# Start-up and first-steps reordering: earlier second sequence, first reciprocal root on VectorE, weight-generation pipeline one step later

A Trainium2 kernel in raw Bass, reviewed for correctness before it was run.

## The reference

~~~python
import numpy as np
import jax
import jax.numpy as jnp
def _softmax(x, axis=-1):
    return jax.nn.softmax(x, axis=axis)
def _gelu(x):
    return jax.nn.gelu(x, approximate=True)
def _silu(x):
    return jax.nn.silu(x)
def _sigmoid(x):
    return jax.nn.sigmoid(x)
def _layernorm(x, axis=-1, eps=1e-05):
    m = jnp.mean(x, axis=axis, keepdims=True)
    v = jnp.var(x, axis=axis, keepdims=True)
    return (x - m) / jnp.sqrt(v + eps)
def _scatter_add(tgt, idx, src, axis=0):
    return tgt.at[idx].add(src)
def _segment_sum(src, seg, n):
    return jax.ops.segment_sum(src, seg, n)
kernel_name = 'mk_cond_seq_d2_seqx_r4_045e4b'
def setup_inputs(seed: int=0):
    np.random.seed(seed)
    _w = jnp.asarray
    def _rec_inputs():
        import jax
        import jax.numpy as jnp
        _rk = jax.random.key(seed)
        x = -0.0003929 + 0.9999 * jax.random.normal(jax.random.fold_in(_rk, 1), (32, 256, 256), jnp.float32)
        _lenS = 256 - jax.random.randint(jax.random.fold_in(_rk, 7), (32,), 0, max(1, 256 // 4) + 1, jnp.int32)
        _lenS2 = 256 - jax.random.randint(jax.random.fold_in(_rk, 8), (32,), 0, max(1, 256 // 4) + 1, jnp.int32)
        cond_256 = -0.0209273 + 1.04763 * jax.random.normal(jax.random.fold_in(_rk, 11), (32, 64), jnp.float32)
        return (x, cond_256)
    x, cond_256 = _rec_inputs()
    def _L0_cond_setup():
        import jax, jax.numpy as jnp
        import numpy as np
        EPS = 1e-06
        def act_quant(x):
            scale = 127.0 / jnp.clip(jnp.max(jnp.abs(x), axis=-1, keepdims=True), 1e-05, None)
            return jnp.clip(jnp.round(x * scale), -128.0, 127.0) / scale
        def weight_quant(w):
            scale = 1.0 / jnp.clip(jnp.mean(jnp.abs(w)), 1e-05, None)
            return jnp.clip(jnp.round(w * scale), -1.0, 1.0) / scale
        key = jax.random.key(seed)
        k0, k1, k2, k3, k4 = jax.random.split(key, 5)
        B, S, D, FF, C = (4, 1024, 256, 1024, 64)
        return {'x': jax.random.normal(k0, (B, S, D), jnp.float32), 'cond': jax.random.normal(k1, (B, C), jnp.float32), 'norm_w': jax.random.normal(k2, (D, C), jnp.float32) * 0.02, 'up_w': jax.random.normal(k3, (2 * FF, D), jnp.float32) * 0.02, 'down_w': jax.random.normal(k4, (D, FF), jnp.float32) * 0.02}
    _L0_cond_all = _L0_cond_setup()
    _L0_cond_in = {k: v for k, v in _L0_cond_all.items() if k in ('norm_w', 'up_w', 'down_w')}
    del _L0_cond_all
    def _L1_cond_setup():
        import jax, jax.numpy as jnp
        import numpy as np
        DIM = 256
        BN = 128
        H = 64
        DELTA_SCALE = 0.1
        key = jax.random.key(seed)
        ks = jax.random.split(key, 10)
        B, L = (16, 512)
        def init(k, shape, fan_in):
            bound = 1.0 / np.sqrt(fan_in)
            return jax.random.uniform(k, shape, jnp.float32, -bound, bound)
        return {'x': jax.random.normal(ks[0], (B, L, DIM), jnp.float32), 'h_lang': jax.random.normal(ks[1], (B, H), jnp.float32), 'Wd': init(ks[2], (BN, DIM), DIM), 'bd': init(ks[3], (BN,), DIM), 'Wu': init(ks[4], (DIM, BN), BN), 'bu': init(ks[5], (DIM,), BN), 'Wdd': init(ks[6], (BN * DIM, H), H), 'bdd': init(ks[7], (BN * DIM,), H), 'Wdu': init(ks[8], (DIM * BN, H), H), 'bdu': init(ks[9], (DIM * BN,), H)}
    _L1_cond_all = _L1_cond_setup()
    _L1_cond_in = {k: v for k, v in _L1_cond_all.items() if k in ('Wd', 'bd', 'Wu', 'bu', 'Wdd', 'bdd', 'Wdu', 'bdu')}
    del _L1_cond_all
    return {'x': x, 'cond_256': cond_256, 'L0_cond_norm_w': _L0_cond_in['norm_w'], 'L0_cond_up_w': _L0_cond_in['up_w'], 'L0_cond_down_w': _L0_cond_in['down_w'], 'L1_cond_Wd': _L1_cond_in['Wd'], 'L1_cond_bd': _L1_cond_in['bd'], 'L1_cond_Wu': _L1_cond_in['Wu'], 'L1_cond_bu': _L1_cond_in['bu'], 'L1_cond_Wdd': _L1_cond_in['Wdd'], 'L1_cond_bdd': _L1_cond_in['bdd'], 'L1_cond_Wdu': _L1_cond_in['Wdu'], 'L1_cond_bdu': _L1_cond_in['bdu']}
def reference(x, cond_256, L0_cond_norm_w, L0_cond_up_w, L0_cond_down_w, L1_cond_Wd, L1_cond_bd, L1_cond_Wu, L1_cond_bu, L1_cond_Wdd, L1_cond_bdd, L1_cond_Wdu, L1_cond_bdu):
    import jax
    import jax.numpy as jnp
    def _L0_cond_ref(x, cond, norm_w, up_w, down_w):
        import jax, jax.numpy as jnp
        import numpy as np
        EPS = 1e-06
        def act_quant(x):
            scale = 127.0 / jnp.clip(jnp.max(jnp.abs(x), axis=-1, keepdims=True), 1e-05, None)
            return jnp.clip(jnp.round(x * scale), -128.0, 127.0) / scale
        def weight_quant(w):
            scale = 1.0 / jnp.clip(jnp.mean(jnp.abs(w)), 1e-05, None)
            return jnp.clip(jnp.round(w * scale), -1.0, 1.0) / scale
        scale = cond @ norm_w.T + 1.0
        ms = jnp.mean(x * x, axis=-1, keepdims=True)
        h = x * (scale[:, None, :] * jax.lax.rsqrt(ms + EPS))
        u = h @ up_w.T
        val, gate = jnp.split(u, 2, axis=-1)
        h = val * jax.nn.gelu(gate, approximate=False)
        hq = h + jax.lax.stop_gradient(act_quant(h) - h)
        wq = down_w + jax.lax.stop_gradient(weight_quant(down_w) - down_w)
        y = hq @ wq.T
        return y + x
    def _L1_cond_ref(x, h_lang, Wd, bd, Wu, bu, Wdd, bdd, Wdu, bdu):
        import jax, jax.numpy as jnp
        import numpy as np
        DIM = 256
        BN = 128
        H = 64
        DELTA_SCALE = 0.1
        B, L, D = x.shape
        dWd = ((h_lang @ Wdd.T + bdd) * DELTA_SCALE).reshape(B, BN, D)
        dWu = ((h_lang @ Wdu.T + bdu) * DELTA_SCALE).reshape(B, D, BN)
        Wd_b = Wd + dWd
        Wu_b = Wu + dWu
        down = jax.nn.relu(jnp.einsum('bld,bnd->bln', x, Wd_b) + bd)
        up = jnp.einsum('bln,bdn->bld', down, Wu_b) + bu
        return x + up
    x = _L0_cond_ref(x, cond_256, L0_cond_norm_w, L0_cond_up_w, L0_cond_down_w)
    x = _L1_cond_ref(x, cond_256, L1_cond_Wd, L1_cond_bd, L1_cond_Wu, L1_cond_bu, L1_cond_Wdd, L1_cond_bdd, L1_cond_Wdu, L1_cond_bdu)
    return x
_drawn_inputs = setup_inputs
def setup_inputs(seed=0):
    import zlib
    import numpy as np
    out = dict(_drawn_inputs(seed))
    spreads = {}
    factors = {'L0_cond_norm_w': 8.0, 'L1_cond_bd': 3.18}
    for name, (base, spread) in spreads.items():
        noise = np.random.default_rng([zlib.crc32(name.encode()), seed]).standard_normal(out[name].shape)
        drawn = base * np.exp(spread * noise) if base else spread * noise
        out[name] = jnp.asarray(drawn.astype(out[name].dtype))
    for name, factor in factors.items():
        out[name] = (out[name] * factor).astype(out[name].dtype)
    return out
~~~

## The kernel before

This version passed the check below.

Parts that the change does not touch are left out, as marked.

~~~python
from contextlib import ExitStack
import concourse.bass as bass
from concourse import mybir
F32 = mybir.dt.float32
F16 = mybir.dt.float16
BF16 = mybir.dt.bfloat16
I32 = mybir.dt.int32
ALU = mybir.AluOpType
ACT = mybir.ActivationFunctionType
AX = mybir.AxisListType
P = 128
B, S, D = 32, 256, 256
C = 64
FF = 1024
BN = 128
TPB = S // P
NT = B * TPB
KD = D // P
JF = FF // P
NC = FF // 512
DELTA_SCALE = 0.1
RMS_EPS = 1e-6
QUANT_EPS = 1e-5
QMAX = 127.0
ROUND = 1.5 * 2.0 ** 23
RSQRT_GUESS = float(0x5F3759DF)
GCH = 16
BCH = 8
CHUNK = GCH * P
NGC = P // GCH
NBK = P // BCH
NGEN = 2 * NGC
GENERATED = 2 * NGEN
POOL_COLS = 1152
POOL_PIECES = 4
U_SCALE = 256.0
W_SCALE = 256.0
C_SCALE = 16.0
A_SCALE = 256.0
XT_SLOTS = 2
XN_SLOTS = 4
QT_SLOTS = 3
AM_SLOTS = 8
X1_SLOTS = 20
X1N_SLOTS = 4
X1T_SLOTS = 3
AD_SLOTS = 3
OUT_SLOTS = 3
N_SMALL = 6
N_NEWTON = 11
IDLE_FIRST = 8
IDLE_SECOND = 12
LAST_T = NT - 1
LAST_B = B - 1
LAST_ORDER = (1, 0)
HALF = FF // 2
PIECE = HALF // 2
DOWN = 3
def adapter_step(b):
    return max(2 * b + 7, NGEN + 4 + (4 * b + 2) // 3)
ADAPT = [adapter_step(b) for b in range(B)]
def adapter_splits(s):
    return [b for b in range(B) if (min(ADAPT[b] - 2, NT - 4 + b - (B - 4)) if b < LAST_B else NT - 2) == s]
def scales(s):
    return [b for b in range(1, B) if max(2 * b - 2, 1) == s]
def chunk(s, lag):
    return [s - 1 - lag] if 0 <= s - 1 - lag < NGEN else []
def sequences(s, lead):
    return [b for b in range(B) if ADAPT[b] - lead == s]
def outputs(s):
    return sequences(s, -1)
def split_tiles(s):
    return [t for t in range(NT) if max(ADAPT[t // TPB] - 4 + t % TPB, t + DOWN) == s]
def after(engine, semaphore, count):
    if count > 0:
        engine.wait_ge(semaphore, count)
def build(nc, xT, xn, condT, norm_wT, up_wT, down_wT, WdT, bd, WuT, bu, WddT, bddT, WduT, bduT, out):
    with ExitStack() as ctx:
        def sb(name, shape, dt):
            return ctx.enter_context(nc.sbuf_tensor(name, shape, dt))
        def sem(name):
            return ctx.enter_context(nc.semaphore(name))
        ones = sb("ones", [P, P], F32)
        zero = sb("zero", [P, 1], F32)
        threehalf = sb("threehalf", [P, TPB], F32)
# ... lines 86 to 133 left out
        bank = [ctx.enter_context(nc.psum_tensor(f"bank{i}", [P, 512], F32)) for i in range(8)]
# ... lines 135 to 160 left out
        up_ready = sem("up_ready")
        absum_ready = sem("absum_ready")
        absum_full = sem("absum_full")
        tern_ready = sem("tern_ready")
        base_ready = sem("base_ready")
        w_scaled = sem("w_scaled")
        w_hi_p = sem("w_hi_p")
        w_hi_v = sem("w_hi_v")
        w_lo_v = sem("w_lo_v")
        w_lo_p = sem("w_lo_p")
        gen_full = sem("gen_full")
        gen_done = sem("gen_done")
        xs_hi_done = sem("xs_hi_done")
        xs_done = sem("xs_done")
        sq_done = sem("sq_done")
        ms_done = sem("ms_done")
        guess_done = sem("guess_done")
        newton = sem("newton")
        rms_done = sem("rms_done")
        u_full = sem("u_full")
        gelu_done = sem("gelu_done")
        hid_done = sem("hid_done")
        amax_done = sem("amax_done")
        amax127_done = sem("amax127_done")
        qscale_done = sem("qscale_done")
        deq_done = sem("deq_done")
        q_done = sem("q_done")
# ... lines 188 to 235 left out
        def _(sp):
            def load_x(b):
                after(sp, xs_done, b - XT_SLOTS + 1)
                sp.dma_start(xT_s[:, b % XT_SLOTS], xT[b]).then_inc(ld_xT[b % XT_SLOTS], 16)
                after(sp, x1_done, (b - XN_SLOTS + 1) * TPB)
                sp.dma_start(xn_s[:, b % XN_SLOTS], xn[b]).then_inc(ld_xn[b % XN_SLOTS], 16)
            def load_chunk(q):
                after(sp, w_lo_v, q - 1)
                after(sp, w_lo_p, q - 1)
                src, at = (WddT, q) if q < NGC else (WduT, q - NGC)
                sp.dma_start(stage[:, q % 2, :], src[:, at * CHUNK:(at + 1) * CHUNK]).then_inc(ld_stage[q % 2], 16)
            def transpose_q(t):
                sp.wait_ge(qn_done, t + 1)
                after(sp, y_full, t - QT_SLOTS + 1)
                sp.sem_inc(turn)
                sp.dma_start(qT[:, t % QT_SLOTS], qn[:, t % 2], transpose=True).then_inc(qT_done[t % QT_SLOTS], 16)
            def transpose_x1(t):
                if t < LAST_T - 3:
                    sp.wait_ge(x1_lo_done, t + 1)
                else:
                    sp.wait_ge(x1_hi_done, t + 1)
                    sp.wait_ge(low60_done, 1)
                after(sp, mid_full, t // TPB - X1T_SLOTS + 1)
                sp.sem_inc(turn)
                sp.dma_start(x1T[:, t // TPB % X1T_SLOTS, :, t % TPB], x1n[:, t % X1N_SLOTS].rearrange("p h d -> p (h d)"),
                             transpose=True).then_inc(x1T_done[t % X1N_SLOTS], 16)
            def store(b):
                sp.wait_ge(out_done, b + 1)
                sp.dma_start(out[b], out_s[:, b % OUT_SLOTS]).then_inc(stored[b % OUT_SLOTS], 16)
            def store_last():
                for n, i in enumerate(LAST_ORDER):
                    sp.wait_ge(out_done, LAST_B + 1 + n)
                    sp.dma_start(out[LAST_B, :, i], late_out[:, i]).then_inc(stored_last, 16)
            sp.dma_start(cond2[0:C, :], condT).then_inc(ld_cond, 16)
            load_x(0)
            for n in range(NC * KD):
                sp.dma_start(raw_up[:, n // KD, n % KD], up_wT[:, n // KD, n % KD]).then_inc(ld_up[n], 16)
            sp.dma_start(raw_down, down_wT).then_inc(ld_down, 16)
            load_x(1)
            load_chunk(0)
            for i, (w, b) in enumerate(((WdT, bddT), (WuT, bduT))):
                sp.dma_start(base[:, i, :], w).then_inc(ld_small, 16)
                sp.dma_start(bias_raw[:, i, :], b).then_inc(ld_small, 16)
            sp.dma_start(bd_col[:], bd).then_inc(ld_small, 16)
            sp.dma_start(bu_row[:], bu.to_broadcast([P, D])).then_inc(ld_small, 16)
            load_chunk(1)
            for s in range(NT):
                for t in split_tiles(s - 1):
                    transpose_x1(t)
                if s >= 1:
                    transpose_q(s - 1)
                for b in sequences(s, -2):
                    store(b)
                if s % TPB == 0 and s // TPB + 2 < B:
                    load_x(s // TPB + 2)
                for q in chunk(s, -2):
                    if q >= 2:
                        load_chunk(q)
            transpose_x1(LAST_T - 3)
            for b in range(B - 4, LAST_B):
                store(b)
            store_last()
            sp.wait_ge(turn, 2 * NT - 4)
            for i in range(OUT_SLOTS):
                sp.wait_ge(stored[i], 16 * len(range(i, LAST_B, OUT_SLOTS)))
            sp.wait_ge(stored_last, 16 * TPB)
        @block.gpsimd
        def _(pool):
            nc.gpsimd.memset(threehalf[:], 1.5).then_inc(const_ready, 1)
            nc.gpsimd.memset(zero[:], 0.0).then_inc(const_ready, 1)
            nc.gpsimd.memset(cdiag_hi[:], 0.0).then_inc(const_ready, 1)
            nc.gpsimd.memset(cdiag_lo[:], 0.0).then_inc(const_ready, 1)
            nc.gpsimd.memset(ones[:], 1.0).then_inc(const_ready, 1)
            def low_part(q):
                pool.wait_ge(w_hi_p, q + 1)
                piece = POOL_COLS // POOL_PIECES
                for i in range(POOL_PIECES):
                    cols = slice(CHUNK - POOL_COLS + i * piece, CHUNK - POOL_COLS + (i + 1) * piece)
                    ins = nc.gpsimd.tensor_tensor(wsplit[:, q % 2, 1, cols], stage[:, q % 2, cols],
                                                  wsplit[:, q % 2, 0, cols], ALU.subtract)
                ins.then_inc(w_lo_p, 1)
            def rsqrt(b):
                nh, y, tmp = nwt[:, 1], nwt[:, 2], nwt[:, 3]
                pool.wait_ge(guess_done, b * 2 + 2)
                for n in range(3):
                    at = b * N_NEWTON + 4 * n
                    if n:
                        pool.wait_ge(newton, at)
                    nc.gpsimd.tensor_tensor(tmp, y, y, ALU.mult).then_inc(newton, 1)
                    pool.wait_ge(newton, at + 1)
                    nc.gpsimd.tensor_tensor(tmp, tmp, nh, ALU.mult).then_inc(newton, 1)
                    pool.wait_ge(newton, at + 2)
                    nc.gpsimd.tensor_tensor(tmp, tmp, threehalf[:], ALU.add).then_inc(newton, 1)
                    pool.wait_ge(newton, at + 3)
                    if n < 2:
                        nc.gpsimd.tensor_tensor(y, y, tmp, ALU.mult).then_inc(newton, 1)
                    else:
                        after(pool, hid_done, (b - XN_SLOTS + 1) * TPB * NC)
                        nc.gpsimd.tensor_tensor(rms[:, b % XN_SLOTS], y, tmp, ALU.mult).then_inc(rms_done, 1)
            def dequantization(t):
                if t == 0:
                    pool.wait_ge(tern_ready, 1)
                pool.wait_ge(amax127_done, t + 1)
                a = amax[:, t % AM_SLOTS]
                nc.gpsimd.tensor_tensor(a[:, 3:4], a[:, 1:2], wsum[:, 1:2], ALU.mult).then_inc(deq_done, 1)
            def adapter_low(b):
                pool.wait_ge(ad_hi_done, b * 2 + 2)
                for w in range(2):
                    src, hi, lo = ad_views(b, w)
                    ins = nc.gpsimd.tensor_tensor(lo, src, hi, ALU.subtract)
                ins.then_inc(ad_done, 1)
            def identity():
                pool.wait_ge(const_ready, 5)
                for out_i in (ident, ident_b):
                    nc.gpsimd.affine_select(out_i[:], ones[:], [[-1, P]], ALU.is_equal, 0.0, base=0, channel_multiplier=1
                                            ).then_inc(ident_ready, 1)
            def residual_low_60():
                pool.wait_ge(x1_hi_done, LAST_T - 2)
                parts = x1n[:, (LAST_T - 3) % X1N_SLOTS]
                nc.gpsimd.tensor_tensor(parts[:, 1], x1[:, (LAST_T - 3) % X1_SLOTS], parts[:, 0], ALU.subtract
                                        ).then_inc(low60_done, 1)
            def output_bias_last():
                for i in LAST_ORDER:
                    pool.wait_ge(x1_done, LAST_T + i)
                    nc.gpsimd.tensor_tensor(late_out[:, i], x1[:, (LAST_T - 1 + i) % X1_SLOTS], bu_row[:], ALU.add
                                            ).then_inc(outb_done, 1)
            def output_bias(b):
                if b == 0:
                    pool.wait_ge(ld_small, 16 * N_SMALL)
                pool.wait_ge(x1_done, b * TPB + TPB)
                after(pool, stored[b % OUT_SLOTS], 16 * (b // OUT_SLOTS))
                for i in range(TPB):
                    nc.gpsimd.tensor_tensor(out_s[:, b % OUT_SLOTS, i], x1[:, (b * TPB + i) % X1_SLOTS], bu_row[:], ALU.add
                                            ).then_inc(outb_done, 1)
            def middle_low(b):
                pool.wait_ge(relu_done, b * 2 + 2)
                whole, hi, lo = mids(b)
                nc.gpsimd.tensor_tensor(lo, whole, hi, ALU.subtract).then_inc(mid_done, 1)
            rsqrt(0)
            for s in range(NT):
                for b in sequences(s, -1):
                    middle_low(b)
                if s >= 2:
                    dequantization(s - 2)
                for b in sequences(s, 0):
                    output_bias(b)
                if s == 1:
                    rsqrt(1)
                for q in chunk(s, 0):
                    low_part(q)
                for b in scales(s):
                    if b > 1:
                        rsqrt(b)
                for b in adapter_splits(s):
                    adapter_low(b)
                if s == NT - 4:
                    identity()
# ... lines 393 to 402 left out
        def _(act):
            def high_part(q):
                act.wait_ge(ld_stage[q % 2], slot_count(q, 2))
                after(act, gen_full, 2 * q - 2)
                first, rest = slice(CHUNK - POOL_COLS, CHUNK), slice(0, CHUNK - POOL_COLS)
                nc.scalar.activation(stage[:, q % 2, first], stage[:, q % 2, first], ACT.Copy, scale=W_SCALE
# ... lines 409 to 412 left out
                nc.scalar.copy(wsplit[:, q % 2, 0, first], stage[:, q % 2, first]).then_inc(w_hi_p, 1)
            def scaled_high(b):
                act.wait_ge(scale_ready, 1)
                act.wait_ge(ld_xT[b % XT_SLOTS], slot_count(b, XT_SLOTS))
                after(act, u_full, (b - 1) * TPB * NC)
                for k in range(KD):
                    nc.scalar.activation(xs_hi[:, b % 2, k], xT_s[:, b % XT_SLOTS, k], ACT.Copy,
                                         scale=scaleT[:, k, b:b + 1]).then_inc(xs_hi_done, 1)
            def squares(b):
                after(act, sq_done, b * TPB)
                act.wait_ge(ld_xn[b % XN_SLOTS], slot_count(b, XN_SLOTS))
                after(act, ms_done, b - XN_SLOTS + 1)
                for i in range(TPB):
                    nc.scalar.activation(sq_junk[:, i], xn_s[:, b % XN_SLOTS, i], ACT.Square,
                                         accum_out=ssum[:, b % XN_SLOTS, i:i + 1]).then_inc(sq_done, 1)
            def gelu(t, c):
                if c == 0 and t % TPB == 0:
                    act.wait_ge(rms_done, t // TPB + 1)
                after(act, hid_done, (t - 1) * NC + c + 1)
                act.wait_ge(u_full, t * NC + c + 1)
                nc.scalar.activation(gel[:, c], u_gate[c][:], ACT.Gelu,
                                     scale=rms[:, t // TPB % XN_SLOTS, t % TPB:t % TPB + 1]).then_inc(gelu_done, 1)
            def gelu_piece(i):
                after(act, hid_done, LAST_T * NC)
                act.wait_ge(u_full, LAST_T * NC + 2 + i)
                nc.scalar.activation(gel[:, 1, i * PIECE:(i + 1) * PIECE], piece_gate[i][:, 0:PIECE], ACT.Gelu,
                                     scale=rms[:, LAST_B % XN_SLOTS, LAST_T % TPB:LAST_T % TPB + 1]).then_inc(gelu_done, 1)
            def quantize(t):
                act.wait_ge(qscale_done, t + 1)
# ... lines 442 to 471 left out
            def relu_last():
                act.wait_ge(mid_done, B - 2)
                act.wait_ge(o_full, B - 2)
                for n, i in enumerate(LAST_ORDER):
                    cols = slice(i * P, (i + 1) * P)
                    act.wait_ge(mid_full, LAST_B + 1 + n)
                    nc.scalar.activation(late_mid[:, cols], last_mid_ps[i][:, 0:P], ACT.Relu, bias=bd_col[:, 0:1],
                                         scale=1.0 / A_SCALE).then_inc(relu_done, 1)
            def relu(b):
                if b == 0:
                    act.wait_ge(ld_small, 16 * N_SMALL)
                act.wait_ge(mid_full, b + 1)
                if b < B - 3:
                    after(act, mid_done, b)
                    after(act, o_full, b)
                if b == B - 2:
                    act.wait_ge(mid_done, b - 1)
                    act.wait_ge(o_full, b - 1)
                for dst in mids(b)[0:2]:
                    nc.scalar.activation(dst, mid_ps[:, 0:S], ACT.Relu, bias=bd_col[:, 0:1],
                                         scale=1.0 / A_SCALE).then_inc(relu_done, 1)
            act.dma_start(normw[:], norm_wT).then_inc(ld_cond, 16)
            act.dma_start(cond2[C:2 * C, :], condT).then_inc(ld_cond, 16)
            act.wait_ge(const_ready, 2)
            nc.scalar.activation(warm[:], zero[:], ACT.Gelu)
            scaled_high(0)
            squares(0)
            for n in range(NC * KD):
                act.wait_ge(ld_up[n], 16)
                nc.scalar.activation(up_part(up_hi, n // KD, n % KD), raw_up[:, n // KD, n % KD], ACT.Copy, scale=U_SCALE
                                     ).then_inc(up_hi_ready, 1)
            for s in range(NT):
                for b in sequences(s, -1):
                    relu(b)
                gelu(s, 0)
                if s == 0:
                    act.wait_ge(ld_down, 16)
                    nc.scalar.activation(tern[:].rearrange("p j d -> p (j d)"), raw_down, ACT.Abs,
                                         accum_out=wsum[:, 0:1]).then_inc(absum_ready, 1)
                if s >= 1:
                    quantize(s - 1)
                if s < LAST_T:
                    for t in split_tiles(s):
                        residual_high(t)
                if s >= 1:
                    quantized(s - 1)
                if s < LAST_T:
                    gelu(s, 1)
                for q in chunk(s, 0):
                    high_part(q)
                if s % TPB == 0 and s // TPB + 1 < B:
                    scaled_high(s // TPB + 1)
                for b in scales(s + 1):
                    squares(b)
            residual_high(LAST_T - 3)
            gelu_piece(0)
            gelu_piece(1)
            relu(B - 4)
            quantize(LAST_T)
            quantized(LAST_T)
            qT_evacuate()
            residual_high(LAST_T - 2)
            residual_high(LAST_T - 1)
# ... lines 535 to 540 left out
        def _(dve):
            dve.wait_ge(scale_full, 1)
            nc.vector.tensor_scalar(scaleT[:], mid_ps[:, 0:KD * B].rearrange("p (k b) -> p k b", k=KD),
                                    1.0, None, ALU.add).then_inc(scale_ready, 1)
            dve.wait_ge(ld_cond, 16 * 3)
            dve.wait_ge(const_ready, 4)
            for half in range(2):
                rows = slice(half * C, (half + 1) * C)
                nc.vector.tensor_scalar(cdiag_hi[rows, half], cond2[rows], C_SCALE, None, ALU.mult
                                        ).then_inc(cdiag_ready, 1)
            for half in range(2):
                rows = slice(half * C, (half + 1) * C)
                dve.wait_ge(cdiag_ready, half + 1)
                nc.vector.scalar_tensor_tensor(out=cdiag_lo[rows, half], in0=cond2[rows], scalar=C_SCALE,
                                               in1=cdiag_hi[rows, half], op0=ALU.mult, op1=ALU.subtract
                                               ).then_inc(cdiag_ready, 1)
            def low_part(q):
                cols = slice(0, CHUNK - POOL_COLS)
                dve.wait_ge(w_hi_v, q + 1)
                nc.vector.scalar_tensor_tensor(out=wsplit[:, q % 2, 1, cols], in0=stage[:, q % 2, cols], scalar=W_SCALE,
                                               in1=wsplit[:, q % 2, 0, cols], op0=ALU.mult, op1=ALU.subtract
                                               ).then_inc(w_lo_v, 1)
            def evacuate(q, n):
                w = q // NGC
                at = (q % NGC * 2 + n) * 2 * BCH
                if q == 0:
                    dve.wait_ge(base_ready, 2)
                dve.wait_ge(gen_full, 2 * q + n + 1)
                nc.vector.scalar_tensor_tensor(
                    out=adapt[:, w, :, at:at + 2 * BCH].rearrange("p b m -> p m b"),
                    in0=gen_ps[(2 * q + n) % 3][:].rearrange("p (m b) -> p m b", b=B),
                    scalar=DELTA_SCALE * A_SCALE / (W_SCALE * C_SCALE),
                    in1=base[:, w, at:at + 2 * BCH].unsqueeze(2).to_broadcast([P, 2 * BCH, B]),
                    op0=ALU.mult, op1=ALU.add).then_inc(gen_done, 1)
            def base_sum():
                dve.wait_ge(ld_small, 16 * N_SMALL)
                nc.vector.scalar_tensor_tensor(out=base[:], in0=bias_raw[:], scalar=DELTA_SCALE, in1=base[:],
                                               op0=ALU.mult, op1=ALU.add).then_inc(base_ready, 1)
                dve.wait_ge(base_ready, 1)
                nc.vector.tensor_scalar(base[:], base[:], A_SCALE, None, ALU.mult).then_inc(base_ready, 1)
            def ternary():
                dve.wait_ge(absum_full, 1)
                nc.vector.tensor_scalar(wsum[:, 1:2], sum_ps, 1.0 / (D * FF), QUANT_EPS, ALU.mult, ALU.max
                                        ).then_inc(tern_ready, 1)
                dve.wait_ge(tern_ready, 1)
                nc.vector.reciprocal(wsum[:, 2:3], wsum[:, 1:2]).then_inc(tern_ready, 1)
                dve.wait_ge(tern_ready, 2)
                nc.vector.tensor_scalar(raw_down, raw_down, wsum[:, 2:3], ROUND, ALU.mult, ALU.add
                                        ).then_inc(tern_ready, 1)
                dve.wait_ge(tern_ready, 3)
                nc.vector.tensor_scalar(raw_down, raw_down, ROUND + 1.0, ROUND - 1.0, ALU.min, ALU.max
                                        ).then_inc(tern_ready, 1)
                dve.wait_ge(tern_ready, 4)
                nc.vector.tensor_scalar(tern[:].rearrange("p j d -> p (j d)"), raw_down, ROUND, None,
                                        ALU.subtract).then_inc(tern_ready, 1)
            def scaled_low(b):
                dve.wait_ge(xs_hi_done, b * KD + KD)
                for k in range(KD):
                    ins = nc.vector.scalar_tensor_tensor(
                        out=xs_lo[:, b % 2, k], in0=xT_s[:, b % XT_SLOTS, k], scalar=scaleT[:, k, b:b + 1],
                        in1=xs_hi[:, b % 2, k], op0=ALU.mult, op1=ALU.subtract)
                ins.then_inc(xs_done, 1)
            def rsqrt_guess(b):
                dve.wait_ge(sq_done, b * TPB + TPB)
                after(dve, rms_done, b)
                nc.vector.tensor_scalar(nwt[:, 0], ssum[:, b % XN_SLOTS], U_SCALE ** 2 / D, RMS_EPS * U_SCALE ** 2,
                                        ALU.mult, ALU.add).then_inc(ms_done, 1)
                dve.wait_ge(ms_done, b + 1)
                nc.vector.tensor_scalar(nwt[:, 2].bitcast(I32), nwt[:, 0].bitcast(I32), -0.5, RSQRT_GUESS,
                                        ALU.mult, ALU.add).then_inc(guess_done, 1)
                nc.vector.tensor_scalar(nwt[:, 1], nwt[:, 0], -0.5, None, ALU.mult).then_inc(guess_done, 1)
            def gate(t, c):
                dve.wait_ge(gelu_done, t * NC + c + 1)
                if c == 0:
                    after(dve, qn_done, t - 1)
                nc.vector.scalar_tensor_tensor(
                    out=hid[:, t % 2, c * 512:(c + 1) * 512], in0=u_val[c][:],
                    scalar=rms[:, t // TPB % XN_SLOTS, t % TPB:t % TPB + 1], in1=gel[:, c],
                    op0=ALU.mult, op1=ALU.mult).then_inc(hid_done, 1)
            def quant_scale(t):
                a = amax[:, t % AM_SLOTS]
# ... lines 622 to 629 left out
            def gate_piece(i):
                dve.wait_ge(gelu_done, LAST_T * NC + 2 + i)
                cols = slice(HALF + i * PIECE, HALF + (i + 1) * PIECE)
                nc.vector.scalar_tensor_tensor(
                    out=hid[:, LAST_T % 2, cols], in0=piece_val[i][:, 0:PIECE],
                    scalar=rms[:, LAST_B % XN_SLOTS, LAST_T % TPB:LAST_T % TPB + 1], in1=gel[:, 1, i * PIECE:(i + 1) * PIECE],
                    op0=ALU.mult, op1=ALU.mult).then_inc(hid_done, 1)
            def maximum_second():
                cols = slice(HALF, HALF + PIECE)
# ... lines 639 to 643 left out
                dve.wait_ge(amax_done, LAST_T + 3)
                nc.vector.tensor_tensor(a[:, 0:1], a[:, 0:1], a[:, 1:2], ALU.max).then_inc(amax_done, 1)
            def maximum_first():
                dve.wait_ge(hid_done, LAST_T * NC + 1)
# ... lines 648 to 650 left out
                dve.wait_ge(amax_done, LAST_T + 1)
                nc.vector.tensor_scalar(a[:, 0:1], a[:, 0:1], QUANT_EPS, None, ALU.max).then_inc(amax_done, 1)
            def quantize_last():
                slot = LAST_T % 2
# ... lines 655 to 698 left out
            def total_last():
                for n, i in enumerate(LAST_ORDER):
                    dve.wait_ge(o_full, LAST_B + 1 + n)
                    dve.wait_ge(outb_done, LAST_B * TPB + n + 1)
                    nc.vector.scalar_tensor_tensor(out=late_out[:, i], in0=last_out_ps[i][:, 0:D], scalar=1.0 / A_SCALE,
                                                   in1=late_out[:, i], op0=ALU.mult, op1=ALU.add).then_inc(out_done, 1)
            def residual(t):
                dve.wait_ge(y_full, t + 1)
# ... lines 707 to 709 left out
                nc.vector.scalar_tensor_tensor(
                    out=x1[:, t % X1_SLOTS], in0=(late_y_ps if t == LAST_T - 1 else y_ps)[:, 0:D], scalar=amax[:, t % AM_SLOTS, 3:4],
                    in1=xn_s[:, t // TPB % XN_SLOTS, t % TPB], op0=ALU.mult, op1=ALU.add).then_inc(x1_done, 1)
            def residual_low(t):
                dve.wait_ge(x1_hi_done, NT if t >= LAST_T - 1 else t + 1)
                parts = x1n[:, t % X1N_SLOTS]
                nc.vector.tensor_tensor(parts[:, 1], x1[:, t % X1_SLOTS], parts[:, 0], ALU.subtract
                                        ).then_inc(x1_lo_done, 1)
            def adapter_high(b):
                if b < B - 2:
                    after(dve, o_full, b - AD_SLOTS + 1)
                if b == 0:
                    dve.wait_ge(gen_done, GENERATED)
                for w in range(2):
                    src, hi, _ = ad_views(b, w)
                    nc.vector.tensor_scalar(hi, src, 1.0, None, ALU.mult).then_inc(ad_hi_done, 1)
            def total(b):
                dve.wait_ge(o_full, b + 1)
                dve.wait_ge(outb_done, b * TPB + TPB)
                o = out_s[:, b % OUT_SLOTS].rearrange("p t d -> p (t d)")
                nc.vector.scalar_tensor_tensor(out=o, in0=out_ps[b % 2][:], scalar=1.0 / A_SCALE,
                                               in1=o, op0=ALU.mult, op1=ALU.add).then_inc(out_done, 1)
            scaled_low(0)
            rsqrt_guess(0)
            for n in range(NC * KD):
                c, k = n // KD, n % KD
                dve.wait_ge(up_hi_ready, n + 1)
                nc.vector.scalar_tensor_tensor(out=up_part(up_lo, c, k), in0=raw_up[:, c, k], scalar=U_SCALE,
                                               in1=up_part(up_hi, c, k), op0=ALU.mult, op1=ALU.subtract
                                               ).then_inc(up_ready, 1)
            for s in range(NT):
                gate(s, 0)
                if s % TPB == 1 and s // TPB + 1 < B:
                    scaled_low(s // TPB + 1)
                if s == 1:
                    rsqrt_guess(1)
                    ternary()
                if s == 2:
                    base_sum()
                if s >= DOWN:
                    residual(s - DOWN)
                for b in sequences(s, -2):
                    total(b)
                for q in chunk(s, 2):
                    evacuate(q, 0)
                    evacuate(q, 1)
                for b in scales(s):
                    if b > 1:
                        rsqrt_guess(b)
                for b in adapter_splits(s):
                    adapter_high(b)
                if s < LAST_T:
                    gate(s, 1)
                    quant_scale(s)
                    for t in split_tiles(s):
                        residual_low(t)
                for q in chunk(s, 0):
                    low_part(q)
            maximum_first()
            gate_piece(0)
            maximum_second()
            gate_piece(1)
            quantize_last()
            residual(LAST_T - 2)
# ... lines 774 to 786 left out
            total_last()
        @block.tensor
        def _(pe):
            def idle(n):
                for _ in range(n):
                    nc.tensor.matmul(out_ps[0][:, 0:P], ones[:], ones[:], start=True, stop=True)
            pe.wait_ge(const_ready, 5)
            idle(IDLE_FIRST)
            pe.wait_ge(ld_cond, 16 * 3)
            for k in range(KD):
                ins = nc.tensor.matmul(mid_ps[:, k * B:(k + 1) * B], normw[:, k * P:(k + 1) * P], cond2[0:C, :],
                                       start=True, stop=True)
            ins.then_inc(scale_full, 1)
            idle(IDLE_SECOND)
            pe.wait_ge(cdiag_ready, 4)
            pe.wait_ge(scale_ready, 1)
            def up(t, c):
                after(pe, gelu_done, (t - 1) * NC + c + 1)
                after(pe, hid_done, (t - 1) * NC + c + 1)
                cols = slice(t % TPB * P, (t % TPB + 1) * P)
                for k in range(KD):
                    passes = ((xs_hi, up_hi), (xs_hi, up_lo), (xs_lo, up_hi))
                    for n, (a, w) in enumerate(passes):
                        if t == 0 and n == 0:
                            pe.wait_ge(up_hi_ready, c * KD + k + 1)
                        if t == 0 and n == 1:
                            pe.wait_ge(up_ready, c * KD + k + 1)
                        for v, dst in enumerate((u_val[c], u_gate[c])):
                            ins = nc.tensor.matmul(dst[:], a[:, t // TPB % 2, k, cols], w[:, c, k, v, :],
                                                   start=(k == 0 and n == 0), stop=(k == KD - 1 and n == 2))
                ins.then_inc(u_full, 1)
            def down(t):
                if t == 0:
                    pe.wait_ge(tern_ready, 5)
                pe.wait_ge(qT_done[t % QT_SLOTS], slot_count(t, QT_SLOTS))
                if t < LAST_T - 1:
                    after(pe, x1_done, t)
                else:
                    pe.wait_ge(out_done, B - 4)
                for f in range(JF):
                    ins = nc.tensor.matmul((late_y_ps if t == LAST_T - 1 else y_ps)[:, 0:D], qT[:, t % QT_SLOTS, f], tern[:, f],
                                           start=(f == 0), stop=(f == JF - 1))
                ins.then_inc(y_full, 1)
# ... lines 830 to 910 left out
            def middle_last(i):
# ... lines 912 to 918 left out
                for n, (w, part) in enumerate(((hi, 0), (lo, 0), (hi, 1))):
                    if i == 1 and n == 2:
                        pe.wait_ge(x63T_lo_done, 1)
                    for k in range(KD):
                        ins = nc.tensor.matmul(last_mid_ps[i][:, 0:P], w[:, 0, k * P:(k + 1) * P],
                                               x1T[:, LAST_B % X1T_SLOTS, part * KD + k, i],
                                               start=(k == 0 and n == 0), stop=(k == KD - 1 and n == 2))
                ins.then_inc(mid_full, 1)
            def output_last():
                w_hi, w_lo = ad_parts(LAST_B)
                for count, i in enumerate(LAST_ORDER):
                    pe.wait_ge(last_mid_done, count + 1)
                    passes = ((late_mid_hi, w_hi), (late_mid_hi, w_lo), (late_mid_lo, w_hi))
                    for n, (a, w) in enumerate(passes):
                        ins = nc.tensor.matmul(last_out_ps[i][:, 0:D], a[:, i * P:(i + 1) * P], w[:, 1],
                                               start=(n == 0), stop=(n == 2))
                    ins.then_inc(o_full, 1)
            for s in range(NT):
                if s % TPB == 0:
                    pe.wait_ge(xs_done, s // TPB + 1)
                up(s, 0)
                if s == 1:
                    pe.wait_ge(absum_ready, 1)
                    nc.tensor.matmul(sum_ps, ones[:], wsum[:, 0:1], start=True, stop=True).then_inc(absum_full, 1)
                if s >= DOWN:
                    down(s - DOWN)
                if s < LAST_T:
                    up(s, 1)
                else:
                    up_last(0)
                    up_last(1)
                for q in chunk(s, 1):
                    generate(q)
                for b in outputs(s):
                    output(b)
                for b in sequences(s, 0):
                    middle(b)
            down(LAST_T - 2)
            middle(B - 3)
            output(B - 4)
            down(LAST_T - 1)
# ... lines 960 to 975 left out
def kernel(x, cond_256, L0_cond_norm_w, L0_cond_up_w, L0_cond_down_w, L1_cond_Wd, L1_cond_bd, L1_cond_Wu,
# ... lines 977 to 999 left out
    args = [nc.dram_tensor(f"in_{n}", a.shape, F32, kind="ExternalInput").ap() for n, a in arrays.items()]
    args.append(nc.dram_tensor("out_0", (B, P, TPB, D), F32, kind="ExternalOutput").ap())
# ... lines 1002 to 1005 left out
~~~

## The change

The change shortens the ramp-up of the fused kernel. The first reciprocal square root runs on VectorE instead of GpSimd, sequence 1 is scaled and squared right after the first GELU, and x loads are issued ahead of less urgent ones. The adapter base sum moves to GpSimd, and the ternary quantisation of the down weights is split over two steps. The generation chunks and adapter schedule start one step later, and the up-projection takes the `xs_lo` pass before the `up_lo` pass.

~~~diff
--- before.py
+++ after.py
@@ -48,24 +48,24 @@
 OUT_SLOTS = 3
 N_SMALL = 6
 N_NEWTON = 11
 IDLE_FIRST = 8
-IDLE_SECOND = 12
+IDLE_SECOND = 9
 LAST_T = NT - 1
 LAST_B = B - 1
 LAST_ORDER = (1, 0)
 HALF = FF // 2
 PIECE = HALF // 2
 DOWN = 3
 def adapter_step(b):
-    return max(2 * b + 7, NGEN + 4 + (4 * b + 2) // 3)
+    return max(2 * b + 7, NGEN + 5 + (4 * b + 2) // 3)
 ADAPT = [adapter_step(b) for b in range(B)]
 def adapter_splits(s):
     return [b for b in range(B) if (min(ADAPT[b] - 2, NT - 4 + b - (B - 4)) if b < LAST_B else NT - 2) == s]
 def scales(s):
     return [b for b in range(1, B) if max(2 * b - 2, 1) == s]
 def chunk(s, lag):
-    return [s - 1 - lag] if 0 <= s - 1 - lag < NGEN else []
+    return [s - 2 - lag] if 0 <= s - 2 - lag < NGEN else []
 def sequences(s, lead):
     return [b for b in range(B) if ADAPT[b] - lead == s]
 def outputs(s):
     return sequences(s, -1)
@@ -174,8 +174,9 @@
         xs_done = sem("xs_done")
         sq_done = sem("sq_done")
         ms_done = sem("ms_done")
         guess_done = sem("guess_done")
+        first_root = sem("first_root")
         newton = sem("newton")
         rms_done = sem("rms_done")
         u_full = sem("u_full")
         gelu_done = sem("gelu_done")
@@ -269,11 +270,12 @@
             sp.dma_start(cond2[0:C, :], condT).then_inc(ld_cond, 16)
             load_x(0)
             for n in range(NC * KD):
                 sp.dma_start(raw_up[:, n // KD, n % KD], up_wT[:, n // KD, n % KD]).then_inc(ld_up[n], 16)
+            load_x(1)
             sp.dma_start(raw_down, down_wT).then_inc(ld_down, 16)
-            load_x(1)
             load_chunk(0)
+            load_x(2)
             for i, (w, b) in enumerate(((WdT, bddT), (WuT, bduT))):
                 sp.dma_start(base[:, i, :], w).then_inc(ld_small, 16)
                 sp.dma_start(bias_raw[:, i, :], b).then_inc(ld_small, 16)
             sp.dma_start(bd_col[:], bd).then_inc(ld_small, 16)
@@ -285,9 +287,9 @@
                 if s >= 1:
                     transpose_q(s - 1)
                 for b in sequences(s, -2):
                     store(b)
-                if s % TPB == 0 and s // TPB + 2 < B:
+                if s % TPB == 0 and 2 < s // TPB + 2 < B:
                     load_x(s // TPB + 2)
                 for q in chunk(s, -2):
                     if q >= 2:
                         load_chunk(q)
@@ -317,9 +319,9 @@
             def rsqrt(b):
                 nh, y, tmp = nwt[:, 1], nwt[:, 2], nwt[:, 3]
                 pool.wait_ge(guess_done, b * 2 + 2)
                 for n in range(3):
-                    at = b * N_NEWTON + 4 * n
+                    at = (b - 1) * N_NEWTON + 4 * n
                     if n:
                         pool.wait_ge(newton, at)
                     nc.gpsimd.tensor_tensor(tmp, y, y, ALU.mult).then_inc(newton, 1)
                     pool.wait_ge(newton, at + 1)
@@ -366,22 +368,30 @@
                 after(pool, stored[b % OUT_SLOTS], 16 * (b // OUT_SLOTS))
                 for i in range(TPB):
                     nc.gpsimd.tensor_tensor(out_s[:, b % OUT_SLOTS, i], x1[:, (b * TPB + i) % X1_SLOTS], bu_row[:], ALU.add
                                             ).then_inc(outb_done, 1)
+            def base_sum():
+                pool.wait_ge(ld_small, 16 * N_SMALL)
+                nc.gpsimd.tensor_scalar(bias_raw[:], bias_raw[:], DELTA_SCALE, None, ALU.mult).then_inc(base_ready, 1)
+                pool.wait_ge(base_ready, 1)
+                nc.gpsimd.tensor_tensor(base[:], base[:], bias_raw[:], ALU.add).then_inc(base_ready, 1)
+                pool.wait_ge(base_ready, 2)
+                nc.gpsimd.tensor_scalar(base[:], base[:], A_SCALE, None, ALU.mult).then_inc(base_ready, 1)
             def middle_low(b):
                 pool.wait_ge(relu_done, b * 2 + 2)
                 whole, hi, lo = mids(b)
                 nc.gpsimd.tensor_tensor(lo, whole, hi, ALU.subtract).then_inc(mid_done, 1)
-            rsqrt(0)
             for s in range(NT):
+                if s == 0:
+                    rsqrt(1)
                 for b in sequences(s, -1):
                     middle_low(b)
                 if s >= 2:
                     dequantization(s - 2)
                 for b in sequences(s, 0):
                     output_bias(b)
                 if s == 1:
-                    rsqrt(1)
+                    base_sum()
                 for q in chunk(s, 0):
                     low_part(q)
                 for b in scales(s):
                     if b > 1:
@@ -504,8 +514,11 @@
                 for b in sequences(s, -1):
                     relu(b)
                 gelu(s, 0)
                 if s == 0:
+                    scaled_high(1)
+                    squares(1)
+                    gelu(0, 1)
                     act.wait_ge(ld_down, 16)
                     nc.scalar.activation(tern[:].rearrange("p j d -> p (j d)"), raw_down, ACT.Abs,
                                          accum_out=wsum[:, 0:1]).then_inc(absum_ready, 1)
                 if s >= 1:
@@ -514,16 +527,17 @@
                     for t in split_tiles(s):
                         residual_high(t)
                 if s >= 1:
                     quantized(s - 1)
-                if s < LAST_T:
+                if 0 < s < LAST_T:
                     gelu(s, 1)
                 for q in chunk(s, 0):
                     high_part(q)
-                if s % TPB == 0 and s // TPB + 1 < B:
+                if s % TPB == 0 and 1 < s // TPB + 1 < B:
                     scaled_high(s // TPB + 1)
                 for b in scales(s + 1):
-                    squares(b)
+                    if b > 1:
+                        squares(b)
             residual_high(LAST_T - 3)
             gelu_piece(0)
             gelu_piece(1)
             relu(B - 4)
@@ -563,34 +577,30 @@
             def evacuate(q, n):
                 w = q // NGC
                 at = (q % NGC * 2 + n) * 2 * BCH
                 if q == 0:
-                    dve.wait_ge(base_ready, 2)
+                    dve.wait_ge(base_ready, 3)
                 dve.wait_ge(gen_full, 2 * q + n + 1)
                 nc.vector.scalar_tensor_tensor(
                     out=adapt[:, w, :, at:at + 2 * BCH].rearrange("p b m -> p m b"),
                     in0=gen_ps[(2 * q + n) % 3][:].rearrange("p (m b) -> p m b", b=B),
                     scalar=DELTA_SCALE * A_SCALE / (W_SCALE * C_SCALE),
                     in1=base[:, w, at:at + 2 * BCH].unsqueeze(2).to_broadcast([P, 2 * BCH, B]),
                     op0=ALU.mult, op1=ALU.add).then_inc(gen_done, 1)
-            def base_sum():
-                dve.wait_ge(ld_small, 16 * N_SMALL)
-                nc.vector.scalar_tensor_tensor(out=base[:], in0=bias_raw[:], scalar=DELTA_SCALE, in1=base[:],
-                                               op0=ALU.mult, op1=ALU.add).then_inc(base_ready, 1)
-                dve.wait_ge(base_ready, 1)
-                nc.vector.tensor_scalar(base[:], base[:], A_SCALE, None, ALU.mult).then_inc(base_ready, 1)
-            def ternary():
+            def ternary_first():
                 dve.wait_ge(absum_full, 1)
                 nc.vector.tensor_scalar(wsum[:, 1:2], sum_ps, 1.0 / (D * FF), QUANT_EPS, ALU.mult, ALU.max
                                         ).then_inc(tern_ready, 1)
                 dve.wait_ge(tern_ready, 1)
                 nc.vector.reciprocal(wsum[:, 2:3], wsum[:, 1:2]).then_inc(tern_ready, 1)
                 dve.wait_ge(tern_ready, 2)
                 nc.vector.tensor_scalar(raw_down, raw_down, wsum[:, 2:3], ROUND, ALU.mult, ALU.add
                                         ).then_inc(tern_ready, 1)
+            def ternary_second():
                 dve.wait_ge(tern_ready, 3)
                 nc.vector.tensor_scalar(raw_down, raw_down, ROUND + 1.0, ROUND - 1.0, ALU.min, ALU.max
                                         ).then_inc(tern_ready, 1)
+            def ternary_third():
                 dve.wait_ge(tern_ready, 4)
                 nc.vector.tensor_scalar(tern[:].rearrange("p j d -> p (j d)"), raw_down, ROUND, None,
                                         ALU.subtract).then_inc(tern_ready, 1)
             def scaled_low(b):
@@ -728,40 +738,59 @@
                 dve.wait_ge(outb_done, b * TPB + TPB)
                 o = out_s[:, b % OUT_SLOTS].rearrange("p t d -> p (t d)")
                 nc.vector.scalar_tensor_tensor(out=o, in0=out_ps[b % 2][:], scalar=1.0 / A_SCALE,
                                                in1=o, op0=ALU.mult, op1=ALU.add).then_inc(out_done, 1)
+            def rsqrt_first():
+                nh, y, tmp = nwt[:, 1], nwt[:, 2], nwt[:, 3]
+                for n in range(3):
+                    dve.wait_ge(guess_done, 2)
+                    after(dve, first_root, 3 * n)
+                    nc.vector.tensor_tensor(tmp, y, y, ALU.mult).then_inc(first_root, 1)
+                    dve.wait_ge(first_root, 3 * n + 1)
+                    nc.vector.tensor_tensor(tmp, tmp, nh, ALU.mult).then_inc(first_root, 1)
+                    dve.wait_ge(first_root, 3 * n + 2)
+                    if n < 2:
+                        nc.vector.scalar_tensor_tensor(out=y, in0=tmp, scalar=1.5, in1=y, op0=ALU.add, op1=ALU.mult
+                                                       ).then_inc(first_root, 1)
+                    else:
+                        nc.vector.scalar_tensor_tensor(out=rms[:, 0], in0=tmp, scalar=1.5, in1=y, op0=ALU.add, op1=ALU.mult
+                                                       ).then_inc(rms_done, 1)
             scaled_low(0)
             rsqrt_guess(0)
+            rsqrt_first()
             for n in range(NC * KD):
                 c, k = n // KD, n % KD
                 dve.wait_ge(up_hi_ready, n + 1)
                 nc.vector.scalar_tensor_tensor(out=up_part(up_lo, c, k), in0=raw_up[:, c, k], scalar=U_SCALE,
                                                in1=up_part(up_hi, c, k), op0=ALU.mult, op1=ALU.subtract
                                                ).then_inc(up_ready, 1)
             for s in range(NT):
                 gate(s, 0)
-                if s % TPB == 1 and s // TPB + 1 < B:
-                    scaled_low(s // TPB + 1)
-                if s == 1:
+                if s == 0:
+                    scaled_low(1)
                     rsqrt_guess(1)
-                    ternary()
                 if s == 2:
-                    base_sum()
+                    ternary_second()
+                    ternary_third()
                 if s >= DOWN:
                     residual(s - DOWN)
                 for b in sequences(s, -2):
                     total(b)
                 for q in chunk(s, 2):
                     evacuate(q, 0)
                     evacuate(q, 1)
+                if s % TPB == 1 and 1 < s // TPB + 1 < B:
+                    scaled_low(s // TPB + 1)
                 for b in scales(s):
                     if b > 1:
                         rsqrt_guess(b)
                 for b in adapter_splits(s):
                     adapter_high(b)
                 if s < LAST_T:
                     gate(s, 1)
                     quant_scale(s)
+                    if s == 1:
+                        ternary_first()
                     for t in split_tiles(s):
                         residual_low(t)
                 for q in chunk(s, 0):
                     low_part(q)
@@ -804,13 +833,15 @@
                 after(pe, gelu_done, (t - 1) * NC + c + 1)
                 after(pe, hid_done, (t - 1) * NC + c + 1)
                 cols = slice(t % TPB * P, (t % TPB + 1) * P)
                 for k in range(KD):
-                    passes = ((xs_hi, up_hi), (xs_hi, up_lo), (xs_lo, up_hi))
+                    passes = ((xs_hi, up_hi), (xs_lo, up_hi), (xs_hi, up_lo))
                     for n, (a, w) in enumerate(passes):
+                        if t % TPB == 0 and c == 0 and k == 0 and a is xs_lo:
+                            pe.wait_ge(xs_done, t // TPB + 1)
                         if t == 0 and n == 0:
                             pe.wait_ge(up_hi_ready, c * KD + k + 1)
-                        if t == 0 and n == 1:
+                        if t == 0 and n == 2:
                             pe.wait_ge(up_ready, c * KD + k + 1)
                         for v, dst in enumerate((u_val[c], u_gate[c])):
                             ins = nc.tensor.matmul(dst[:], a[:, t // TPB % 2, k, cols], w[:, c, k, v, :],
                                                    start=(k == 0 and n == 0), stop=(k == KD - 1 and n == 2))
@@ -936,18 +967,18 @@
             for s in range(NT):
                 if s % TPB == 0:
                     pe.wait_ge(xs_done, s // TPB + 1)
                 up(s, 0)
-                if s == 1:
-                    pe.wait_ge(absum_ready, 1)
-                    nc.tensor.matmul(sum_ps, ones[:], wsum[:, 0:1], start=True, stop=True).then_inc(absum_full, 1)
                 if s >= DOWN:
                     down(s - DOWN)
                 if s < LAST_T:
                     up(s, 1)
                 else:
                     up_last(0)
                     up_last(1)
+                if s == 1:
+                    pe.wait_ge(absum_ready, 1)
+                    nc.tensor.matmul(sum_ps, ones[:], wsum[:, 0:1], start=True, stop=True).then_inc(absum_full, 1)
                 for q in chunk(s, 1):
                     generate(q)
                 for b in outputs(s):
                     output(b)
~~~

## The check

The check is the build for the chip, then a run in the instruction-level simulator with its race detector on. The run must end, and the outputs must be finite and agree with the reference within bounds. The ways it can end:

A. it passes
B. a data race: two accesses to the same memory (SBUF, PSUM or DRAM) that nothing orders, a PSUM bank conflict among them
C. a semaphore race: a wait that different increments can meet, or an increment or clear that is not ordered with a wait and can change what the wait sees
D. deadlock or hang: instructions wait on each other for ever, whether the build finds the cycle, the simulator stops, or the run times out
E. NaN or inf turns up in an output or on the way
F. wrong values: finite, but they differ from the reference by more than the check allows
G. a read of memory that was never written or still holds another tile's data, or an access out of bounds
H. the build refuses the kernel: no space, an operand or instruction that the hardware rules do not allow, or a check of the builder such as low-precision accumulation
I. the chip stops the program with an error

## The review, before the run

**First root.** `rsqrt_first` counts `first_root` to 3, 6 and 8, and its last write increments `rms_done`. Its waits, `3 * n`, `3 * n + 1` and `3 * n + 2`, match. The arithmetic `(tmp + 1.5) * y` equals the Pool version.

`rms_done` now has two incrementers. `rsqrt_guess(1)` waits `after(dve, rms_done, b)` before the `guess_done` that frees Pool's `rsqrt(1)`. Pool's increment therefore cannot satisfy the first GELU's wait, and `nwt` is not overwritten early. With `at = (b - 1) * N_NEWTON + 4 * n`, `newton` starts at 0 for b=1 and at 11 for b=2, as its 11 increments per call require. `threehalf` stays ordered through DVE's `const_ready` wait and `guess_done`.

**Sequences 1 and 2.** Each call occurs exactly once.
- `scaled_high(1)`, `squares(1)`, `gelu(0, 1)` and `scaled_low(1)` run at s=0, and the loop conditions exclude them later.
- `load_x(2)` waits for `xs_done` 1, so xT slot 0 is free. Nothing leading to that increment needs a later SP transfer.
- `scaled_high(2)` waits `u_full` 4 before reusing slot 0.
- Moving `scaled_low` after `evacuate` is safe: at step s those waits need PE work of step s or earlier, while PE needs `xs_done` at s+1.

**Up passes.** The loop still waits `xs_done` before `up(s, 0)`, so the inner wait is redundant. At t=0 the `up_ready` wait moved to n==2, where `up_lo` is read. Start and stop flags still bracket the group.

**Ternary.** The sum matmul follows `up(1, 1)`, which needs only tile-0 gates. `ternary_first` follows `gate(1, 1)`, and the other two parts run at s=2. `down(0)` at PE s=3 waits `tern_ready` 5 and precedes `generate(0)`. Reuse of the `sum_ps` bank by `down` or `generate` is therefore ordered. `x1` and `adapt` writes also follow the last `raw_down` read through `y_full` or `gen_full`, should `raw_down` alias either.

**Base.** Pool makes three chained increments and `evacuate` waits 3. The result, (base + 0.1·bias)·256, is unchanged. `tensor_scalar` on GpSimd touches SBUF only.

**Generation.** Load q falls at SP step q, high and low parts at q+2, generate at q+3, evacuate at q+4. The last evacuation is at s=19. `adapter_high(0)` is also at 19, later in DVE order, and waits `gen_done` 32. `load_chunk(q)` waits for `low_part(q-2)` at step q, the same relation as before.

**Adapter schedule.** ADAPT is 21, 23, 24, 25, 27, …, 47 (b=19), 48, 49, 51, 53. From b=21 it is unchanged, so the tail keeps its counts.
- Adapter slots: `adapter_high(22)` at 49 needs `output(19)` at 48.
- x1T: tile 44 is transposed at SP 48 and needs `middle(19)` at 47.
- out_s: `output_bias(21)` at 49 needs `store(18)` at 47.
- Step 45 splits tiles 41 and 42; `residual(42)` also runs at 45, before the low part needs it.

**Least trusted place: x1 reuse.** `residual(20)` at s=23 overwrites slot 0, which Pool's `output_bias(0)` now reads at 21. A wait on `outb_done` in `residual` would be met without deadlock. However, `total(0)`, which also waits `outb_done`, moves from DVE step 22 to 23, after `residual(20)`. Protection inherited only from `total` would be lost. However, the three omitted lines aside, printed code gives no such wait. The three omitted lines in `residual` probably hold a direct guard, since `outb_done` counts per tile.

**Numerics.** Only the fp32 accumulation order changes.

A 86%, B 5%, C 1%, D 3%, E 0.5%, F 1.5%, G 0.5%, H 2%, I 0.5%.

Forecast: A

## The result

The version passed the check.

## An earlier try

An earlier version of this change failed with a data race:

~~~text
RaceCondition: Single-core race (core 0)
WRITE(xT_s) without proper synchronization with prior op WRITE(xT_s) that updates ld_xT0 to 32, but this WRITE only waited on ld_xT0 >= 16. Both are SDMA packets (numbered per (queue, engine) ring, over the whole run, in the order their producers registered them): prior is packets on HWDGE queue of SP (qSPDynamicHW) engines 0,1,2,3,4,5,6,7,8,9,10,11,12,13,14,15 (#11 on engine 0); current is packets on HWDGE queue of SP (qSPDynamicHW) engines 0,1,2,3,4,5,6,7,8,9,10,11,12,13,14,15 (#20 on engine 0): same ring (engine 0), but no packet from #11 up to (not including) #20 carries DMB or WB, and a b [cut]
Prior Instruction I-64 :  SP DMACopy wait:S[xs_done]>=1 out=[dt.float32@xT_s_set:[[1024, 128], [1, 512]]] in=[dt.float32@in_xT_set+131072:[[512, 128], [1, 512]]] queue=qSPDynamicHW mode=Copy oob_is_err=True cce_op=AluOpType.bypass single_packet=False ant_dge_precooked=True  update:S[ld_xT0]+=16
[cut]
~~~

From that version to this one:

~~~diff
--- before.py
+++ after.py
@@ -282,19 +282,19 @@
             sp.dma_start(bu_row[:], bu.to_broadcast([P, D])).then_inc(ld_small, 16)
             load_chunk(1)
             for s in range(NT):
                 for t in split_tiles(s - 1):
                     transpose_x1(t)
                 if s >= 1:
                     transpose_q(s - 1)
                 for b in sequences(s, -2):
                     store(b)
-                if s % TPB == 0 and s // TPB + 2 < B:
+                if s % TPB == 0 and 2 < s // TPB + 2 < B:
                     load_x(s // TPB + 2)
                 for q in chunk(s, -2):
                     if q >= 2:
                         load_chunk(q)
             transpose_x1(LAST_T - 3)
             for b in range(B - 4, LAST_B):
                 store(b)
             store_last()
             sp.wait_ge(turn, 2 * NT - 4)
~~~

## Which parts matter

Each of these was run through the same check:

- the change without its part at lines 764 to 950 (from `for t in split_tiles(s):`) of the kernel before: deadlocked ("DeadlockException: Deadlock detected! / simulate(): machine quiescent with 8 timeline(s) still parked — deadlock: /   core 0 I-2147: parked on SemWait { wait: SyncWait { sync_type: semaphore, id: 145, ant_name: Some("qscale_done"), wait_mode: sem_ge_imm, wait_value: Some(3), wait_reg: None }, receive_overhead_ns: 8 }")

## Why

**Loading sequence 2 exactly once.** `load_x(2)` now sits in SP's prologue, and the loop guard reads `2 < s // TPB + 2 < B`, so step 0 no longer issues it.

The earlier try lacked that lower bound and raced. Its prior write reads at offset 131072 = 2 × 65536, which is `xT[2]`. If each DMA puts one packet on engine 0, counting SP's DMAs from 0 makes the prologue's `xT[2]` load #11. The first load of the loop is then #20, at s=0, where `s // TPB + 2` is 2. Those are the two numbers in the message.

Both copies wait for the same `xs_done` 1. That shows that `xT[0]` was consumed, and says nothing of the first copy having landed. The extra increments would also have shifted the slot's load count.

**The ternary split.** `ternary_first` raises `tern_ready` to 3, and `ternary_second` waits for 3. DVE calls the first after `quant_scale(1)` at s=1, and the other two parts after `gate(2, 0)` at s=2.

The run without lines 764 to 950 drops the only call of `ternary_first`. DVE then stops in step 2 at `dve.wait_ge(tern_ready, 3)`. `quant_scale(2)` stands later in that step, so ACT parks in `quantize(2)` at step 3 on `qscale_done` 3. That fits the wait the tool printed, which names no engine.

In the full change the sum matmul follows `up(1, 1)`, which needs only tile-0 work. `ternary_first` therefore gets `absum_full`.

**First root.** `rsqrt_first` raises `first_root` by 3, 3 and 2, and its waits reach 8. It alone can make `rms_done` 1, because `rsqrt_guess(1)` first does `after(dve, rms_done, b)` and only then lets Pool start. Pool's base moved to `(b - 1) * N_NEWTON`. With the old base, `rsqrt(1)` would have waited for `newton` 12, which it alone raises: a deadlock (not run).

**Generation against the adapter.** `chunk` is one step later, so `evacuate(15)` runs at s=19. ADAPT[0] is 21, so `adapter_high(0)` is also at 19 and comes later in DVE's step. With ADAPT[0] left at 20 it would stand at 18 and wait for `gen_done` 32 before the evacuation that completes the count, on the same engine. DVE would deadlock on itself (not run).

**Base sum.** Pool's three instructions wait on each other, and `evacuate` waits for `base_ready` 3. A count left at 2 would not itself cover the multiply by 256 (not run).

**Reuse of x1.** `residual(20)` at s=23 overwrites slot 0, which `output_bias(0)` reads on Pool at step 21. `total(0)` comes after it on DVE, so it gives no order.

The residual reads `amax[:, t % AM_SLOTS, 3:4]`, which `dequantization(20)` writes at Pool step 22. The clean race check implies that this read is ordered, and Pool's `output_bias(0)` stands before that instruction. The same holds for every sequence while ADAPT[b] < 2b + 22. The largest ADAPT[b] − 2b is 21, so this route holds, but it would not with `output_bias` one step later, since Pool calls `dequantization` first in a step. A direct guard may also exist in the lines left out.

**Up passes.** `up_lo` is now read at n==2, and its wait moved there. The `xs_done` wait inside `up` repeats the one in front of `up(s, 0)`.

**Not settled.** The removed part also held the pass order and the place of the sum matmul, so the deadlock says nothing about those two. No run isolates the ADAPT shift, the base sum or the first root. The bank of `sum_ps` is not printed.

## On a chip

The pass covers the simulator's ordering and arithmetic; it does not show that VectorE's first root and GpSimd's base sum give the same bits on silicon, nor that the start-up is faster. No run shown measures either. The dependent GpSimd steps of `base_sum` each wait on the one before. The Trainium skill's "GPSIMD Engine Reference" asks for such a wait where an instruction reads partitions that a different core wrote; these elementwise steps read the partitions they write.

## The review in hindsight

The forecast was right. The deciding work was the count of increments against waits and of steps: `first_root` to 8, `newton` from 0, `base_ready` 3, `tern_ready` 5, and `adapter_high(0)` at 19 behind the last evacuation.

Two places were thin. The review wrote "Each call occurs exactly once" and checked that `load_x(2)` finds slot 0 free, but its list of calls that "the loop conditions exclude" omits `load_x(2)` itself. Its new lower bound, `2 < s // TPB + 2`, is exactly what the earlier try lacked, and evaluating the old condition at s=0 shows the duplicate.

For x1 reuse the review stopped at "The three omitted lines in `residual` probably hold a direct guard". Printed code gave a stronger argument: `residual(20)` consumes `dequantization(20)`, which Pool issues at step 22, after `output_bias(0)` at step 21. The wait itself is not printed, but the version before passed, so that read must be ordered. That would have put an argument in place of the guess, one that holds here and would fail with `output_bias` one step later.

## What to carry to other kernels

When a call moves from a loop into the prologue, evaluate the loop's condition at its first trip: a second issue of the same load raced here, because its wait proved only that the slot had been free. When a chain on one semaphore is split over several steps, find the call of every piece; leaving one out stopped DVE, and the wait the tool printed was on a different semaphore, which the code places on a different engine. So trace a parked wait back to the engine that should raise it.
